# A change to a kernel

A Trainium2 kernel in Tile. Each change is traced through the code before it is run; then its result is given, and at the end why.

## The inputs

From the reference program:

~~~python
kernel_name = 'mk_xattn_ffn_d2_seqx_r4_82c9ed'
~~~

The reference program's inputs, by name, type and shape:

~~~text
x: float32 [16, 128, 512]
ctx_2048: float32 [16, 128, 512]
pos_BxS2: int32 [16, 128]
itok_BxS_4096_4607: int32 [16, 128]
L0_xattn_ln_w: float32 [512]
L0_xattn_ln_b: float32 [512]
L0_xattn_wq: float32 [2048, 512]
L0_xattn_wq_scale: float32 []
L0_xattn_q_in_scale: float32 [512]
L0_xattn_wqx: float32 [2048, 512]
L0_xattn_wqx_scale: float32 []
L0_xattn_qx_in_scale: float32 [512]
L0_xattn_wk: float32 [1024, 512]
L0_xattn_wk_scale: float32 []
L0_xattn_k_in_scale: float32 [512]
L0_xattn_wv: float32 [1024, 512]
L0_xattn_wv_scale: float32 []
L0_xattn_v_in_scale: float32 [512]
L0_xattn_w_kv_x: float32 [2048, 512]
L0_xattn_qln_w: float32 [128]
L0_xattn_qln_b: float32 [128]
L0_xattn_kln_w: float32 [128]
L0_xattn_kln_b: float32 [128]
L0_xattn_qxln_w: float32 [128]
L0_xattn_qxln_b: float32 [128]
L0_xattn_kxln_w: float32 [128]
L0_xattn_kxln_b: float32 [128]
L0_xattn_wproj: float32 [512, 4096]
L0_xattn_proj_w_scale: float32 []
L0_xattn_proj_in_scale: float32 []
L0_xattn_proj_smooth: float32 [4096]
L0_ffn_Wg: float32 [512, 8]
L0_ffn_w1: float32 [8, 512, 2048]
L0_ffn_w2: float32 [8, 2048, 512]
L1_xattn_Wq: float32 [2048, 512]
L1_xattn_Wk: float32 [512, 512]
L1_xattn_Wv: float32 [512, 512]
L1_xattn_Wo: float32 [512, 2048]
L1_xattn_q_norm_w: float32 [128]
L1_xattn_k_norm_w: float32 [128]
L1_ffn_router_w: float32 [8, 512]
L1_ffn_w1: float32 [8, 704, 512]
L1_ffn_w2: float32 [8, 512, 352]
~~~

## The kernel

This version passes the check below. Parts that the changes do not touch are left out, as marked.

~~~python
# ... lines 1 to 4 stand in the diff
from concourse import mybir
from concourse.ap import dram_disjoint_views
from concourse.masks import make_identity
from concourse._compat import with_exitstack
F32 = mybir.dt.float32
BF16 = mybir.dt.bfloat16
I32 = mybir.dt.int32
U32 = mybir.dt.uint32
U16 = mybir.dt.uint16
F32R = mybir.dt.float32r
AF = mybir.ActivationFunctionType
ALU = mybir.AluOpType
AX = mybir.AxisListType
PSUM = bass.MemoryType.PSUM
DRAM = bass.MemoryType.DRAM
P = 128
NB = 16
D = 512
NC = D // P
NH = 16
G0 = 8
G1 = 4
E = 8
SPAN = NB * P
CAP = 640
NBLK0 = CAP // P
SUMS = SPAN + CAP
FF0 = 2048
FF1 = 352
W_UNITS = 16
KEPT_UNITS = {"w1": 4, "w2": 6}
# ... lines 36 to 41 stand in the diff
SCALE = float(np.float32(1.0 / np.sqrt(128.0)))
TWO_PI = float(2.0 * np.pi)
TWO_PI_A = 6.28125
TWO_PI_B = float(np.float32(TWO_PI - TWO_PI_A))
TWO_PI_C = float(TWO_PI - TWO_PI_A - TWO_PI_B)
ROUND = 12582912.0
V_LNW, V_LNB, V_INS, V_SMOOTH, V_QLN, V_SCALARS, V_END = 0, 4, 8, 24, 56, 64, 70
QLN_W, QLN_B, KLN_W, KLN_B, QXLN_W, QXLN_B, KXLN_W, KXLN_B = range(V_QLN, V_QLN + 8)
S_WQ, S_WK, S_WV, S_WQX, S_PROJ_W, S_PROJ_IN = range(V_SCALARS, V_SCALARS + 6)
class InOrder:
    def __init__(self, tc, engine):
        self.tc, self.engine = tc, engine
    def __getattr__(self, name):
        call = getattr(self.engine, name)
        def emit(*args, **kwargs):
            return self.tc.keep_in_program_order(call(*args, **kwargs))
        return emit
class Engines:
    def __init__(self, tc, nc):
        self.tensor, self.vector = InOrder(tc, nc.tensor), InOrder(tc, nc.vector)
        self.scalar, self.gpsimd = InOrder(tc, nc.scalar), InOrder(tc, nc.gpsimd)
        self.sync = nc.sync
class Ops:
    def __init__(self, nc, tc, const):
        self.nc, self.tc, self.uid = nc, tc, 0
        self.ident = self.t(const, [P, P], F32, "ident")
        make_identity(nc, self.ident)
        self.ones = self.t(const, [P, P], F32, "ones")
        nc.gpsimd.memset(self.ones, 1.0)
        self.ones_b = self.t(const, [P, P], BF16, "ones_b")
        nc.gpsimd.memset(self.ones_b, 1.0)
        self.before_b = self.t(const, [P, P], BF16, "before_b")
        nc.gpsimd.affine_select(
            out=self.before_b, in_=self.ones_b, pattern=[[1, P]], compare_op=ALU.is_gt,
            fill=0.0, base=0, channel_multiplier=-1,
        )
        self.iota = self.t(const, [P, P], F32, "iota")
        nc.gpsimd.iota(
            self.iota, pattern=[[1, P]], base=0, channel_multiplier=0,
            allow_small_or_imprecise_dtypes=True,
        )
        self.tok = self.t(const, [P, NB], F32, "tok")
        nc.gpsimd.iota(
            self.tok, pattern=[[P, NB]], base=0, channel_multiplier=1,
            allow_small_or_imprecise_dtypes=True,
        )
        self.tok1 = self.t(const, [P, NB], F32, "tok1")
        nc.gpsimd.iota(
            self.tok1, pattern=[[P, NB]], base=1, channel_multiplier=1,
            allow_small_or_imprecise_dtypes=True,
        )
        self.mhalf = self.t(const, [P, 16], F32, "mhalf")
        nc.gpsimd.memset(self.mhalf, -0.5)
    def t(self, pool, shape, dt, tag, bufs=None):
        self.uid += 1
        return pool.tile(shape, dt, name=f"{tag}_{self.uid}", tag=tag, bufs=bufs)
    def rsqrt(self, out, in_):
        self.nc.gpsimd.tensor_tensor(out, in_, self.mhalf[:, : in_.shape[1]], ALU.pow)
    def ln_stats(self, pool, in_, eps):
        nc = self.nc
        st = self.t(pool, [P, 6], F32, "ln_st", 2)
        mv = self.t(pool, [P, 2], F32, "ln_mv", 2)
        nc.vector.bn_stats(st, in_)
        nc.vector.bn_aggr(mv, st)
        rs = self.t(pool, [P, 1], F32, "ln_rs", 2)
        nc.vector.tensor_scalar(rs, mv[:, 1:2], eps, None, ALU.add)
        return mv, rs
    def layernorm(self, pool, out, in_, eps):
        mv, rs = self.ln_stats(pool, in_, eps)
        self.rsqrt(rs, rs)
        self.nc.vector.tensor_scalar(out, in_, mv[:, 0:1], rs, ALU.subtract, ALU.mult)
    def transpose4(self, psum, in_, n=4):
        ps = self.t(psum, [P, n, P], F32, "tr")
        for c in range(n):
            self.nc.tensor.transpose(ps[:, c, :], in_[:, c * P : (c + 1) * P], self.ident)
        return ps
class Router:
    def __init__(self, ops, pool, x_dram, w, probs, hi_first, rows, turned):
        nc = ops.nc
        self.ops, self.pool, self.x_dram = ops, pool, x_dram
# ... lines 122 to 133 left out
        nc.vector.tensor_scalar(self.base, ops.iota[:, :E], float(SPAN), None, ALU.mult)
class Routing:
    def __init__(self, router, j, x, work, psum):
        self.r, self.j, self.x, self.work, self.psum = router, j, x, work, psum
    def tile(self, shape, dt, tag, bufs):
        return self.r.ops.t(self.work, shape, dt, tag, bufs)
# ... lines 140 to 150 left out
    def turn(self):
        self.ps = self.r.ops.transpose4(self.psum, self.xn)
    def turned(self):
        self.xT = self.tile([P, NC, P], F32, *self.r.turned)
        self.r.ops.nc.scalar.copy(self.xT, self.ps)
    def logits(self):
        r = self.r
        self.pl = r.ops.t(self.psum, [P, D], F32, "mm")
        for c in range(NC):
            r.ops.nc.tensor.matmul(
                self.pl[:, :E], self.xT[:, c, :], r.w[:, c, :], start=(c == 0), stop=(c == NC - 1)
# ... lines 162 to 183 left out
    def choice(self):
# ... lines 185 to 201 left out
        for k in range(2):
            nc.vector.tensor_scalar(
                oh[:, k, :], r.ops.iota[:, :E], ex[:, k : k + 1], None, ALU.is_equal
# ... lines 205 to 213 left out
    def ranks(self):
        ops = self.r.ops
        self.pp = ops.t(self.psum, [P, D], F32, "mm")
        ops.nc.tensor.matmul(self.pp[:, :E], ops.before_b, self.mask, start=True, stop=False)
        ops.nc.tensor.matmul(self.pp[:, :E], ops.ones_b, self.r.macc, start=False, stop=True)
    def slots(self):
# ... lines 220 to 234 left out
        si = self.tile([P, 3, 2], I32, "r_si", 2)
# ... lines 236 to 240 left out
    def parts(self):
        first, second = (1, 0) if self.r.hi_first else (0, 1)
        if not hasattr(self, "one"):
            self.one = self.tile([P, 2, P], F32R, "r_one", 1)
            self.two = self.tile([P, 2, 3 * P], F32R, "r_two", 1)
        return [[self.lohi[:, i, k : k + 1] for i in (first, second)] for k in range(2)]
    def onehots(self):
        r, nc, iota = self.r, self.r.ops.nc, self.r.ops.iota
        for k, (a, b) in enumerate(self.parts()):
            nc.vector.tensor_scalar(self.one[:, k, :], iota, a, None, ALU.is_equal)
            nc.vector.tensor_scalar(
                self.two[:, k, :P], iota, b, r.ops.tok1[:, self.j : self.j + 1], ALU.is_equal,
                ALU.mult,
            )
    def weighted(self):
        nc = self.r.ops.nc
        engine = nc.vector if self.j >= NB - 2 else nc.gpsimd
        for k, (_, b) in enumerate(self.parts()):
            for i in range(2):
                engine.tensor_scalar(
                    self.two[:, k, (i + 1) * P : (i + 2) * P], self.r.ops.iota, b,
                    self.halves[:, i, k : k + 1], ALU.is_equal, ALU.mult,
                )
    def entry(self):
        r = self.r
        self.pt = r.ops.t(self.psum, [P, D], F32, "mm")
        for k in range(2):
            r.ops.nc.tensor.matmul(
                self.pt[:, : 3 * P], self.one[:, k, :], self.two[:, k, :],
# ... lines 270 to 276 left out
def project(ops, psum, xT, w, cols):
    ps = ops.t(psum, [P, D], F32, "mm")
    for c in range(NC):
        ops.nc.tensor.matmul(
            ps, xT[:, c, :], w[:, c, cols], start=(c == 0), stop=(c == NC - 1)
        )
    return ps
# ... lines 284 to 287 left out
BANKS0 = {"mm": 3, "tr": 2, "sc": 1, "pv": 1, "po": 1}
# ... lines 289 to 291 left out
ORDER = (
# ... lines 293 to 318 left out
def heads(a):
    return a.rearrange("p (h d) -> p h d", d=P)
class Layer0:
    def __init__(self, ops, tc, args, x_dram, vec, router, small, wpool, work, dram, banks, kept_pool, ahead):
        self.plain, self.tc = ops.nc, tc
        self.kept_pool, self.ahead = kept_pool, ahead
        ops.nc = Engines(tc, ops.nc)
        nc, t = ops.nc, ops.t
        self.ops, self.args, self.x_dram, self.vec, self.router = ops, args, x_dram, vec, router
        self.wpool, self.work, self.banks = wpool, work, banks
# ... lines 329 to 332 left out
        self.rin = t(small, [P, 16], F32, "rin")
        nc.vector.reciprocal(self.rin, vec[:, V_INS : V_INS + 16])
        self.rsm = t(small, [P, 32], F32, "rsm")
        nc.vector.reciprocal(self.rsm, vec[:, V_SMOOTH : V_SMOOTH + 32])
        self.ws2 = t(small, [P, 4], F32, "ws2")
# ... lines 338 to 340 left out
        self.pscale = t(small, [P, 1], F32, "pscale")
# ... lines 342 to 345 left out
        self.lw = t(small, [P, 8], F32, "lw")
        for i, (col, scale, by) in enumerate((
# ... lines 348 to 350 left out
        )):
            s = 1.0 if scale is None else vec[:, scale : scale + 1]
            nc.vector.tensor_scalar(
                self.lw[:, i : i + 1], vec[:, col : col + 1], s, by, ALU.mult, ALU.mult
# ... lines 355 to 367 left out
    def place(self, quarter, what, dt):
        tag = self.places(what)
        self.units[tag] -= 1
        bufs = KEPT_UNITS.get(tag, W_UNITS)
        return self.ops.t(self.wpool if tag == "w" else self.kept_pool, [P, 2, D], dt, tag, bufs)
    def places(self, what):
        return {"k": "w1", "q0": "w2"}.get(what, "w")
    def pieces_of(self, quarter, what):
        n = NC if self.is_pair(quarter, what) else NC // 2
# ... lines 377 to 392 left out
    def mean(self, w):
        nc = self.ops.nc
        m = self.ops.t(self.wpool, [P, 4], F32, "mean", 8)
        nc.vector.tensor_reduce(m, heads(w), AX.X, ALU.add)
        nc.vector.tensor_scalar(m, m, 1.0 / P, None, ALU.mult)
        return m
    def centre(self, engine, w, m):
        engine.tensor_tensor(
            heads(w), heads(w), m.unsqueeze(2).to_broadcast([P, 4, P]), ALU.subtract
        )
    def prepare(self, quarter, what, i, centre=None):
        ops, nc, t = self.ops, self.ops.nc, self.ops.t
# ... lines 405 to 445 left out
        if ins is not None:
# ... lines 447 to 456 left out
    def find_low(self, quarter, what, i, raw, low):
        ops, nc, t, key = self.ops, self.ops.nc, self.ops.t, (quarter, what)
        made = {}
        def add():
            if key not in self.low:
                self.low[key] = t(self.wpool, [P, NC], F32, "low", 4)
# ... lines 463 to 466 left out
        def total():
            made["ps"] = t(self.banks, [P, D], F32, "mm")
            nc.tensor.matmul(made["ps"][:, :NC], ops.ones, self.low[key], start=True, stop=True)
        def say():
            made["sum"] = t(self.wpool, [P, 1], F32, "low_sum", 4)
            nc.vector.tensor_reduce(made["sum"], made["ps"][:, :NC], AX.X, ALU.add)
            made["any"] = t(self.wpool, [P, 1], I32, "low_any", 4)
            nc.vector.tensor_scalar(made["any"], made["sum"], 0.0, None, ALU.not_equal)
        def register():
            loads, values = self.plain.values_load_multi_w_load_instructions(
                made["any"][0:1, :], engines=(mybir.EngineType.PE,), min_val=0, max_val=1,
                skip_runtime_bounds_check_because="it is the result of a comparison",
            )
            for load in loads:
                self.tc.keep_in_program_order(load)
            self.any_low[key] = values[0]
        def added():
            add()
            self.adds[key] = self.adds.get(key, 0) + 1
            if self.adds[key] == NC:
# ... lines 487 to 502 left out
    def piece_step(self, name, n):
        step, slot = name[1], (name[2], n)
        if step == "l":
            first = self.raws and self.raws[0][0] == 0
            if self.raws and (name[2] == "a" or first or name[2] == "b" and n < 2 * NB):
# ... lines 508 to 517 left out
    def refill(self):
        seen = set()
        for piece in self.pieces:
# ... lines 521 to 523 left out
            plain = what == "v" and not pair
            if tag not in seen and self.units[tag] and (plain or piece in self.made):
# ... lines 526 to 533 left out
        if plain:
# ... lines 535 to 558 left out
    def project(self, n, xT, what):
        quarter = n // NB
        ops, nc = self.ops, self.ops.nc
        ps = ops.t(self.banks, [P, D], F32, "mm")
        pair = self.is_pair(quarter, what)
        ws = [(u, i) for u in self.weight(quarter, what) for i in range(2)]
        for at, (u, i) in enumerate(ws):
            c = at // 2 if pair else at
            nc.tensor.matmul(
                ps, xT[:, c, :], u[:, i, :], start=(at == 0), stop=(at == len(ws) - 1)
            )
        self.used(n, what)
        return ps
    def squares(self, ps):
# ... lines 573 to 575 left out
        for h in range(4):
            nc.scalar.activation(
                sq, ps[:, h * P : (h + 1) * P], AF.Square, accum_out=ss[:, h : h + 1]
# ... lines 579 to 585 left out
    def head_scale(self, ps, rs, tag):
        out = self.ops.t(self.work, [P, D], F32, tag, 1 if tag == "kn" else 2)
        self.ops.nc.vector.tensor_tensor(
            heads(out), heads(ps), rs.unsqueeze(2).to_broadcast([P, 4, P]), ALU.mult
        )
        return out
    def affine(self, pt, col, tag, bufs):
        out = self.ops.t(self.work, [P, 4, P], F32, tag, bufs)
        self.ops.nc.scalar.activation(
            out, pt, AF.Identity, bias=self.lw[:, col + 1 : col + 2],
            scale=self.lw[:, col : col + 1],
# ... lines 597 to 608 left out
    def load(self, n):
        ops, nc, t, work, s = self.ops, self.ops.nc, self.ops.t, self.work, self.at[n]
# ... lines 611 to 614 left out
        if QUARTERS[quarter][0] == 1:
            s["xk"] = t(work, [P, NC, P], F32, "xk", 2)
            nc.sync.dma_start(out=s["xk"], in_=self.args["ctxT"][b])
        else:
            s["xk"] = t(work, [P, NC, P], F32R, "xk", 2)
            self.fetch("k", b, s["xk"])
        if quarter in (1, 2):
            s["lnT"] = t(work, [P, NC, P], F32, "lnT", 2)
            nc.sync.dma_start(out=flat(s["lnT"]), in_=self.kept["lnT"][b])
        if quarter in (1, 3):
            s["xq"] = t(work, [P, NC, P], F32R, "xq", 3)
            self.fetch("q" if quarter == 3 else "qx", b, s["xq"])
    def load_v(self, n):
        ops, t, s = self.ops, self.ops.t, self.at[n]
        quarter, b = divmod(n, NB)
        if QUARTERS[quarter][0] == 1:
            s["xv"] = t(self.work, [P, NC, P], F32, "xv", 2)
            ops.nc.sync.dma_start(out=s["xv"], in_=self.args["ctxT"][b])
        else:
            s["xv"] = t(self.work, [P, NC, P], F32R, "xv", 2)
# ... lines 635 to 639 left out
        self.ops.nc.sync.dma_start(out=x, in_=old)
    def fetch(self, kind, b, out):
        self.ops.nc.sync.dma_start(out=flat(out).bitcast(F32), in_=self.kept[kind][b])
    def step(self, name, n):
        ops, nc, t, work = self.ops, self.ops.nc, self.ops.t, self.work
# ... lines 645 to 651 left out
        if name in STEP_NAMES:
            if quarter == 3:
                if name == "rn1":
                    s["job"] = Routing(self.router, b, s["xr"], work, self.banks)
# ... lines 656 to 679 left out
        elif name == "trK":
            s["k_tr"] = ops.transpose4(self.banks, s["kn"])
# ... lines 682 to 693 left out
        elif name == "xr":
            x = s["xr"]
            nc.vector.scalar_tensor_tensor(x, s["po"], self.pscale, x, ALU.mult, ALU.add)
            nc.sync.dma_start(out=self.x_dram[b], in_=x)
    def norm_step(self, name, b, s):
        ops, nc, t, vec, x = self.ops, self.ops.nc, self.ops.t, self.vec, s["x"]
# ... lines 700 to 706 left out
        elif name == "trX":
            s["x_tr"] = ops.transpose4(self.banks, x)
        else:
            lnT = s["lnT"] = t(self.work, [P, NC, P], F32, "lnT", 2)
            for c in range(NC):
                nc.scalar.activation(
                    lnT[:, c, :], s["x_tr"][:, c, :], AF.Identity,
# ... lines 714 to 717 left out
    def made_step(self, what, kind, b, s):
        ops, nc, t, work = self.ops, self.ops.nc, self.ops.t, self.work
        if what == "mul":
            y = s["y", kind] = t(work, [P, NC, P], BF16, "q_y", 2)
            i = 4 * KINDS.index(kind)
            nc.gpsimd.tensor_tensor(
                y, s["lnT"], self.rin[:, i : i + 4].unsqueeze(2).to_broadcast([P, NC, P]), ALU.mult
# ... lines 725 to 732 left out
        else:
            own = kind in ("q", "qx")
            out = t(work, [P, NC, P], F32R, "xq" if own else "z", 3 if own else 1)
# ... lines 736 to 739 left out
    def chunk_step(self, name, c, n, s):
        ops, nc, t, work = self.ops, self.ops.nc, self.ops.t, self.work
# ... lines 742 to 752 left out
        elif name == "trQ":
            s["q_tr", c] = ops.transpose4(self.banks, s["qn", c])
        elif name == "qT":
            s["qT", c] = self.affine(s["q_tr", c], 0 if half == 0 else 4, "qT", 1)
        elif name == "sc":
            sc = s["sc", c] = t(self.banks, [P, 4, P], F32, "sc")
# ... lines 759 to 779 left out
        elif name == "trP":
            s["p_tr", c] = ops.transpose4(self.banks, flat(s["p", c]))
# ... lines 782 to 784 left out
        elif name == "pv":
            pv = s["pv", c] = t(self.banks, [P, 4, P], F32, "pv")
# ... lines 787 to 791 left out
        elif name == "cy":
            y = s["cy", c] = t(work, [P, 4, P], BF16, "c_y", 2)
            h0 = first_head(quarter) + 4 * c
            for h in range(4):
                nc.scalar.activation(
                    y[:, h, :], s["pv", c][:, h, :], AF.Copy, scale=self.rsm[:, h0 + h : h0 + h + 1]
# ... lines 798 to 807 left out
        elif name == "po":
            if c == 0:
                s["po"] = t(self.banks, [P, D], F32, "po")
            ws = self.weight(quarter, f"p{c}")
            def add(h, i):
                nc.tensor.matmul(
                    s["po"], s["cq", c][:, h, :], ws[h][:, i, :],
# ... lines 815 to 817 left out
            with self.tc.If(self.any_low[quarter, f"p{c}"]):
# ... lines 819 to 853 left out
    def run(self):
        lags = dict(ORDER)
        last = max(lag for name, lag in ORDER if name[0] != "W")
        left = {}
        self.start()
        for period in range(4 * NB + lags["xr"]):
# ... lines 860 to 868 left out
            for at, (name, lag) in enumerate(ORDER):
# ... lines 870 to 887 left out
            for n in range(period - last + 1):
# ... lines 889 to 893 left out
        self.ops.nc = self.plain
def layer0_attention(ops, tc, args, x_dram, vec, router, kept_pool, ahead):
    with ExitStack() as ctx:
        small = ctx.enter_context(tc.tile_pool(name="a_small", bufs=1))
        wpool = ctx.enter_context(tc.tile_pool(name="a_w", bufs=1))
        work = ctx.enter_context(tc.tile_pool(name="a_work", bufs=1))
        dram = ctx.enter_context(tc.tile_pool(name="a_dram", bufs=1, space=DRAM))
        psum = ctx.enter_context(tc.tile_pool(name="a_ps", bufs=1, space=PSUM))
        class Banks:
            def tile(self, shape, dt, name, tag, bufs=None):
                return psum.tile(shape, dt, name=name, tag=tag, bufs=BANKS0[tag])
        Layer0(
            ops, tc, args, x_dram, vec, router, small, wpool, work, dram, Banks(), kept_pool, ahead
# ... lines 907 to 917 left out
def slot_rows(ops, pool, tokens, n, of=0, tag="e"):
# ... lines 919 to 921 left out
    source = t(pool, [P, n], I32, f"{tag}_source")
# ... lines 923 to 926 left out
    nc.vector.tensor_scalar(empty, ids, 0.0, behind, ALU.is_lt, ALU.mult)
    if of:
        part = t(pool, [P, n // of, of], F32, "e_part")
        nc.vector.tensor_scalar(
            part, ops.iota[:, :of].unsqueeze(1).to_broadcast([P, n // of, of]),
            float(NBLK0 - 1), float(P), ALU.min, ALU.mult,
        )
        there = t(pool, [P, n], F32, "e_there")
        nc.vector.tensor_scalar(there, ids, 0.0, None, ALU.is_lt)
        nc.vector.tensor_tensor(part, part, there.rearrange("p (e b) -> p e b", b=of), ALU.mult)
        nc.vector.tensor_tensor(empty, empty, part.rearrange("p e b -> p (e b)"), ALU.add)
    target = t(pool, [P, n], I32, f"{tag}_target")
# ... lines 939 to 950 left out
def rope_tables(ops, args, pool, nw, rope_dram):
    nc, t = ops.nc, ops.t
    H = P // 2
    posi = t(pool, [P, 2, NB], I32, "posi")
# ... lines 955 to 962 left out
    def batch(b):
# ... lines 964 to 978 left out
        for k, (i, w) in enumerate(((0, kw), (1, kw), (1, qw))):
# ... lines 980 to 988 left out
def weights0(ops, args, pool, e, f):
    w1 = ops.t(pool, [P, NC, 256], F32, "w1", KEPT_UNITS["w1"])
    ops.nc.sync.dma_start(out=w1, in_=args["f0_w1"][e, f])
    w2 = ops.t(pool, [P, 2, D], F32, "w2", KEPT_UNITS["w2"])
    ops.nc.sync.dma_start(out=w2, in_=args["f0_w2"][e, f])
    return w1, w2
class Experts0:
    SLICES = FF0 // P
    GROUP = 4
    FULL = NBLK0 - 1
    def __init__(
        self, ops, tc, args, router, x_dram, sum_dram, small, work, psum, kept_pool, zero, begun
    ):
        self.plain, self.tc = ops.nc, tc
        ops.nc = Engines(tc, ops.nc)
        self.ops, self.args, self.work, self.psum = ops, args, work, psum
# ... lines 1005 to 1007 left out
        self.source, self.target = slot_rows(ops, small, self.table[:, :P], P, SPAN // P)
        self.views = dram_disjoint_views(sum_dram, NBLK0)
        self.mark = sum_dram[SUMS - 1 :, :]
        self.xT, self.g, self.h, self.rest, self.outs = {}, {}, {}, {}, {}
        self.w = begun
        self.h_last = ops.t(psum, [P, self.GROUP, P], F32, "hl")
        self.o_last = ops.t(psum, [P, D], F32, "ol")
        ops.nc.vector.memset(self.h_last, 0.0)
        ops.nc.vector.memset(self.o_last, 0.0)
        used = ops.t(small, [P, E], I32, "used")
        last = self.table[:, :P].rearrange("p (e b) -> p e b", e=E)[:, :, self.FULL]
        ops.nc.vector.tensor_scalar(used, last, 0.0, None, ALU.is_gt)
        loads, self.used = self.plain.values_load_multi_w_load_instructions(
            used[0:1, :], engines=(mybir.EngineType.PE,), min_val=0, max_val=1,
            skip_runtime_bounds_check_because="it is the result of a comparison",
        )
        for i in loads:
            tc.keep_in_program_order(i)
    def column(self, e, b):
        return e * (SPAN // P) + b
    def fetch(self, e, b):
        g = self.g[e, b] = self.ops.t(self.work, [P, D], F32, "g", 3)
        col = self.column(e, b)
        gather(self.ops, g, self.x_dram, self.source[:, col : col + 1])
    def turn(self, e, b):
        if b == 0:
            self.xT[e] = self.ops.t(self.work, [P, NC, CAP], F32, "xT", 2)
        ps = self.ops.transpose4(self.psum, self.g.pop((e, b)))
        self.ops.nc.vector.tensor_copy(self.xT[e][:, :, b * P : (b + 1) * P], ps)
    def inner(self, ps, e, k, s):
        w1, at = self.w[e, k // 2][0], k % 2 * P
        for c in range(NC):
            self.ops.nc.tensor.matmul(
                ps, w1[:, c, at : at + P], self.xT[e][:, c, s],
                start=(c == 0), stop=(c == NC - 1),
# ... lines 1043 to 1048 left out
    def first(self, e, k):
# ... lines 1050 to 1052 left out
        ps = self.ops.t(self.psum, [P, n], F32, "h")
        self.inner(ps, e, k, slice(0, n))
        hT = self.h[e, k] = self.ops.t(self.work, [P, n], F32, "hT", 4)
        self.ops.nc.scalar.activation(hT, ps, AF.Relu)
    def second(self, e, *slices):
        if slices[0] == 0:
            self.outs[e] = [self.ops.t(self.psum, [P, D], F32, f"o{b}") for b in range(self.FULL)]
        for b, out in enumerate(self.outs[e]):
# ... lines 1061 to 1064 left out
    def last(self, e, group, before):
        g = self.GROUP
        with self.tc.If(self.used[e]):
            if before is not None:
                for i in range(g):
                    self.outer(self.o_last, e, before * g + i, self.rest[e, before][:, i, :])
            if group is not None:
# ... lines 1072 to 1074 left out
        if group is not None:
# ... lines 1076 to 1082 left out
    def result(self, e, b, out):
        nc = self.ops.nc
        y = self.ops.t(self.work, [P, D], F32, "y", 5)
        col = self.column(e, b)
        weight = self.table[:, P + col : P + col + 1]
# ... lines 1088 to 1091 left out
        scatter_add(self.ops, self.views[b], self.target[:, col : col + 1], y)
    def run(self, extra):
# ... lines 1094 to 1098 left out
        for i, (e, k) in enumerate(steps):
            self.first(e, k)
# ... lines 1101 to 1103 left out
            if at == self.GROUP - 1:
                self.last(e, group, group - 1 if group else None)
            if e and k == 0:
                self.last(e - 1, None, groups - 1)
# ... lines 1108 to 1116 left out
        self.last(E - 1, None, groups - 1)
        self.ops.nc = self.plain
def layer0_experts(ops, tc, args, router, x_dram, sum_dram, small, kept_pool, zero, begun, extra):
    with ExitStack() as ctx:
        work = ctx.enter_context(tc.tile_pool(name="b_work", bufs=1))
        psum = ctx.enter_context(tc.tile_pool(name="b_ps", bufs=1, space=PSUM))
        job = Experts0(
            ops, tc, args, router, x_dram, sum_dram, small, work, psum, kept_pool, zero, begun
# ... lines 1125 to 1148 left out
class Layer1:
# ... lines 1150 to 1155 left out
    def __init__(self, ops, args, x_rows, w, rope_dram, router, out, first, work, banks):
        self.ops, self.args, self.x_rows, self.rope_dram = ops, args, x_rows, rope_dram
        self.first = first
        self.wq, self.wk, self.wv, self.wo = w
        self.router, self.out, self.work, self.banks = router, out, work, banks
        self.at = [{} for _ in range(NB)]
    def load_first(self, b):
        t, nc, s = self.ops.t, self.ops.nc, self.at[b]
        s["cT"] = t(self.first, [P, NC, P], F32, "cT", 2)
        nc.sync.dma_start(out=s["cT"], in_=self.args["ctxT"][b])
        s["rp"] = t(self.first, [P, 3, 2, P], F32, "rp", 3)
        nc.sync.dma_start(out=s["rp"].rearrange("p i s h -> p (i s h)"), in_=self.rope_dram[b])
    def load_x(self, b, tag, bufs):
        s = self.at[b]
        pool = self.first if tag == "xn" else self.work
        s[tag] = self.ops.t(pool, [P, D], F32, tag, bufs)
        self.ops.nc.sync.dma_start(out=s[tag], in_=self.x_rows[b])
    def step(self, name, b):
        s = self.at[b]
        if name in STEP_NAMES:
            if name == "rn1":
                s["job"] = Routing(self.router, b, s["xr"], self.work, self.banks)
# ... lines 1178 to 1186 left out
    def token_step(self, name, b, s):
        ops, nc, t = self.ops, self.ops.nc, self.ops.t
# ... lines 1189 to 1198 left out
        elif name == "trX":
            s["x_tr"] = ops.transpose4(self.banks, s["xn"])
        elif name == "hT":
            s["hT"] = t(self.work, [P, NC, P], F32, "hT", 2)
            nc.scalar.copy(s["hT"], s["x_tr"])
        else:
            nc.vector.tensor_tensor(s["xr"], s["xr"], s["po"], ALU.add)
            nc.sync.dma_start(out=self.out[b * P : (b + 1) * P, :], in_=s["xr"])
    def rotation(self, name, s, key, i):
        ops, nc, t, work = self.ops, self.ops.nc, self.ops.t, self.work
        H = P // 2
        if name == "sq":
            sq = t(work, [P, P], F32, "rms_sq", 2)
            ss = s["ss", key] = t(work, [P, 4], F32, "rms_ss", 4)
            for h in range(4):
                nc.scalar.activation(
                    sq, s["ps", key][:, h * P : (h + 1) * P], AF.Square,
# ... lines 1216 to 1221 left out
        elif name == "n":
            n = s["n", key] = t(work, [P, 4, P], F32, "qn", 2)
            nc.vector.tensor_tensor(
                n, heads(s["ps", key]), s["rs", key].unsqueeze(2).to_broadcast([P, 4, P]), ALU.mult
# ... lines 1226 to 1242 left out
        elif name == "tr":
            s["tr", key] = ops.transpose4(self.banks, flat(s["a", key]))
    def key_step(self, name, r, b, s):
        ops, nc, t = self.ops, self.ops.nc, self.ops.t
        src = s["hT"] if r and name in ("Kp", "Vp") else s["cT"]
        if name == "Kp":
            s["ps", "k", r] = project(ops, self.banks, src, self.wk, slice(0, D))
        elif name == "Vp":
            s["vp", r] = project(ops, self.banks, src, self.wv, slice(0, D))
# ... lines 1252 to 1255 left out
        elif name == "KT":
            if "kT" not in s:
                s["kT"] = t(self.work, [P, G1, 2 * P], F32, "kT", 3)
            nc.scalar.copy(s["kT"][:, :, r * P : (r + 1) * P], s["tr", ("k", r)])
        else:
            if name == "Ksq":
                s["ps", ("k", r)] = s["ps", "k", r]
            self.rotation(name[1:], s, ("k", r), r)
    def query_step(self, name, c, s):
        ops = self.ops
        if name == "p":
            s["ps", c] = project(ops, self.banks, s["hT"], self.wq, slice(c * D, (c + 1) * D))
        elif name == "T":
            s["qT", c] = ops.t(self.work, [P, 4, P], F32, "qT", 2)
            ops.nc.scalar.copy(s["qT", c], s["tr", c])
        else:
            self.rotation(name, s, c, 2)
    def chunk_step(self, name, c, b, s):
        ops, nc, t, work = self.ops, self.ops.nc, self.ops.t, self.work
        what, i = name[:2], int(name[2]) if len(name) > 2 else 0
        if what == "sc":
            sc = s["sc", c, i] = t(self.banks, [P, 2, 2 * P], F32, "sc")
# ... lines 1278 to 1289 left out
            for h in range(2):
                nc.scalar.activation(
                    s["p", c][:, 2 * i + h, :], s["sc", c, i][:, h, :], AF.Exp,
                    bias=s["nm", c, i][:, h : h + 1], scale=1.0,
                    accum_out=s["sm", c][:, 2 * i + h : 2 * i + h + 1],
                )
        elif what == "pn":
            rs = t(work, [P, 4], F32, "sm_rs", 2)
            nc.vector.reciprocal(rs, s["sm", c])
            for h in range(4):
                p = s["p", c][:, h, :]
                nc.vector.tensor_scalar(p, p, rs[:, h : h + 1], None, ALU.mult)
        elif what == "Pt":
            pp = s["pp", c, i] = t(self.banks, [P, 4, P], F32, "tr")
            for h in range(4):
                nc.tensor.transpose(
                    pp[:, h, :], s["p", c][:, h, i * P : (i + 1) * P], ops.ident
                )
        elif what == "PT":
            if ("pT", c) not in s:
                s["pT", c] = t(work, [P, 2, 4, P], F32, "pT", 2)
            copy = nc.vector.tensor_copy if i else nc.scalar.copy
            copy(s["pT", c][:, i], s["pp", c, i])
        elif what == "pv":
            pv = s["pv", c] = t(self.banks, [P, 4, P], F32, "pv")
            for r in range(2):
                nc.tensor.matmul(
                    pv, s["v"][:, r, c * P : (c + 1) * P], s["pT", c][:, r],
                    start=(r == 0), stop=(r == 1),
                )
        elif what == "oT":
            s["oT", c] = t(work, [P, 4, P], F32, "oT", 2)
            nc.scalar.copy(s["oT", c], s["pv", c])
        else:
            if c == 0:
                s["po"] = t(self.banks, [P, D], F32, "po")
            for h in range(4):
                nc.tensor.matmul(
                    s["po"], s["oT", c][:, h, :], self.wo[:, 4 * c + h, :],
                    start=(c == 0 and h == 0), stop=(c == 3 and h == 3),
                )
    def run(self):
        lags = dict(ORDER1)
        last = max(lags.values())
        for b in range(2):
            self.load_first(b)
        for name, b in self.AHEAD:
            self.step(name, b)
        for period in range(NB + last):
            for b, call in (
                (period - lags["Kp0"] + 1, self.load_first),
                (period - lags["xr"] + 1, lambda b: self.load_x(b, "xr", 3)),
            ):
                if 0 <= b < NB and (call != self.load_first or b >= 2):
                    call(b)
            for name, lag in ORDER1:
                if 0 <= period - lag < NB and (name, period - lag) not in self.AHEAD:
                    self.step(name, period - lag)
            if period >= last:
                self.at[period - last].clear()
def layer1_attention(ops, tc, args, x_rows, w, rope_dram, router, out, first):
    with ExitStack() as ctx:
        work = ctx.enter_context(tc.tile_pool(name="c_work", bufs=1))
        psum2 = ctx.enter_context(tc.tile_pool(name="c_ps", bufs=2, space=PSUM))
        psum1 = ctx.enter_context(tc.tile_pool(name="c_ps1", bufs=1, space=PSUM))
        class Banks:
            def tile(self, shape, dt, name, tag, bufs=None):
                pool = psum1 if tag in ("pv", "po") else psum2
                return pool.tile(shape, dt, name=name, tag=tag)
        scheduled, ops.nc = ops.nc, Engines(tc, ops.nc)
        Layer1(ops, args, x_rows, w, rope_dram, router, out, first, work, Banks()).run()
        ops.nc = scheduled
class Blocks1:
    def __init__(self, ops, tc, args, router, x_dram, out, small, work, psum):
        self.ops, self.tc, self.args, self.router = ops, tc, args, router
        self.x_dram, self.out, self.work, self.psum = x_dram, out, work, psum
        nc, t = ops.nc, ops.t
        self.w = t(small, [P, E, FW], F32, "e_w")
        self.load(0)
        self.at = [{} for _ in range(NBLK1)]
        self.tables(small)
    def load(self, e):
        nc, rows = self.ops.nc, slice(e * P, (e + 1) * P)
        nc.sync.dma_start(out=self.w[:, e, :FW1], in_=self.args["f1_w1"][rows, :])
        nc.sync.dma_start(out=self.w[:, e, FW1:], in_=self.args["f1_w2"][rows, :])
    def load_rest(self, s):
        self.ops.nc.vector.tensor_copy(self.w[:, 1, 0:1], s["g"][:, 0:1])
        for e in range(1, E):
            self.load(e)
    def slots(self, small, which, n, tag):
        nc, table = self.ops.nc, self.router.table
        ps = self.ops.t(self.psum, [P, D], F32, "po")
        for i in range(2):
            nc.tensor.matmul(
                ps[:, i * P : i * P + n], table[:, i * P : (i + 1) * P], which,
                start=True, stop=True,
            )
        source, target = slot_rows(self.ops, small, ps[:, :n], n, tag=tag)
        weight = self.ops.t(small, [P, n], F32, f"{tag}_weight")
        nc.vector.tensor_copy(weight, ps[:, P : P + n])
        return source, target, weight
    def tables(self, small):
        ops, nc, t, router = self.ops, self.ops.nc, self.ops.t, self.router
        iota = ops.iota
        n = SPAN // P
        self.block0 = self.slots(small, ops.ident[:, 0:1], 1, "e0")
        self.gather(0, self.at[0])
        pc = t(self.psum, [P, D], F32, "po")
        nc.tensor.matmul(pc[:, :E], ops.ones_b, router.macc, start=True, stop=True)
        count = t(small, [P, E], F32, "count")
        nc.vector.tensor_scalar(count, pc[:, :E], 1.0, None, ALU.max)
        step = t(small, [P, n], F32, "step")
        nc.vector.tensor_scalar(step, iota[:, :n], float(P), None, ALU.mult)
        cmp = t(small, [P, E, n], F32, "cmp")
        nc.vector.tensor_tensor(
            cmp, count.unsqueeze(2).to_broadcast([P, E, n]),
            step.unsqueeze(1).to_broadcast([P, E, n]), ALU.is_gt,
        )
        blocks = t(small, [P, E], F32, "blocks")
        nc.vector.tensor_reduce(blocks, cmp, AX.X, ALU.add)
        end = t(small, [P, E], F32, "end")
        nc.vector.tensor_copy(end[:, 0:1], blocks[:, 0:1])
        for e in range(1, E):
# ... lines 1413 to 1418 stand in the diff
        cmpj = t(small, bj, F32, "cmpj")
        nc.vector.tensor_tensor(
            cmpj, iota[:, :NBLK1].unsqueeze(2).to_broadcast(bj),
            end.unsqueeze(1).to_broadcast(bj), ALU.is_ge,
        )
        eb = t(small, [P, NBLK1], F32, "eb")
        nc.vector.tensor_reduce(eb, cmpj, AX.X, ALU.add)
        nc.vector.tensor_scalar(eb, eb, float(E - 1), None, ALU.min)
        self.col = t(small, [P, NBLK1], I32, "e_col")
        nc.vector.tensor_scalar(self.col, eb, float(FW), None, ALU.mult)
        nc.vector.tensor_tensor(
            cmpj, iota[:, :E].unsqueeze(1).to_broadcast(bj),
            eb.unsqueeze(2).to_broadcast(bj), ALU.is_equal,
        )
        nc.vector.tensor_tensor(cmpj, cmpj, first.unsqueeze(1).to_broadcast(bj), ALU.mult)
        place = t(small, [P, NBLK1], F32, "place")
        nc.vector.tensor_reduce(place, cmpj, AX.X, ALU.add)
        nc.vector.tensor_tensor(place, iota[:, :NBLK1], place, ALU.subtract)
        nc.vector.scalar_tensor_tensor(place, eb, float(n), place, ALU.mult, ALU.add)
        pick = t(small, [P, NBLK1], F32, "pick")
        nc.vector.tensor_scalar(pick, place, ops.tok[:, 0:1], None, ALU.is_equal)
        self.blocks = self.slots(small, pick, NBLK1, "e")
    def column(self, i, j):
        return self.blocks[i][:, j : j + 1] if j else self.block0[i]
    def gather(self, j, s):
# ... lines 1444 to 1474 stand in the diff
    def product(self, j, s):
        self.ops.nc.vector.scalar_tensor_tensor(
            s["act"], s["act"], self.column(2, j), s["h", 1], ALU.mult, ALU.mult
# ... lines 1478 to 1487 stand in the diff
        nc.scalar.copy(s["aT"][:, 0:2, :], s["a_tr"][:, 0:2, :])
# ... lines 1489 to 1499 stand in the diff
    def add(self, j, s):
        scatter_add(self.ops, self.out, self.column(1, j), s["y"])
    def run(self):
        self.plain, self.ops.nc = self.ops.nc, Engines(self.tc, self.ops.nc)
        order = (
            (self.gather, 0), (self.register, 2), (self.first, 3, 0), (self.turn_act, 4),
            (self.turned_act, 4), (self.gate, 3), (self.first, 3, 1), (self.product, 3),
            (self.turn, 2), (self.turned, 2), (self.second, 4), (self.result, 4), (self.add, 4),
        )
        for period in range(NBLK1 + 4):
            for step, lag, *more in order:
                j = period - lag
                if 0 <= j < NBLK1:
                    step(j, self.at[j], *more)
                    if j == 0 and step == self.turned:
                        self.load_rest(self.at[2])
        self.ops.nc = self.plain
def layer1_experts(ops, tc, args, router, x_dram, out):
    with ExitStack() as ctx:
        small = ctx.enter_context(tc.tile_pool(name="d_small", bufs=1))
        work = ctx.enter_context(tc.tile_pool(name="d_work", bufs=1))
        psum = ctx.enter_context(tc.tile_pool(name="d_ps", bufs=2, space=PSUM))
        Blocks1(ops, tc, args, router, x_dram, out, small, work, psum).run()
@with_exitstack
def xattn_moe_two_layers(ctx: ExitStack, tc: tile.TileContext, args, out):
    nc = tc.nc
    const = ctx.enter_context(tc.tile_pool(name="const", bufs=1))
    dram = ctx.enter_context(tc.tile_pool(name="dram", bufs=1, space=DRAM))
    ops = Ops(nc, tc, const)
    t = ops.t
    vec = t(const, [P, V_END], F32, "vec")
    nc.sync.dma_start(out=vec, in_=args["vec"])
    wr = t(const, [P, 2, NC, E], F32, "wr")
    nc.sync.dma_start(out=wr[:, 0], in_=args["wg"])
    nc.sync.dma_start(out=wr[:, 1], in_=args["router"])
    nw = t(const, [P, 2 * P], F32, "nw")
    nc.sync.dma_start(out=nw, in_=args["norms"])
    x0_dram = t(dram, [SPAN, D], F32, "x0_dram")
    x1_dram = t(dram, [SPAN, D], F32, "x1_dram")
    x_dram = t(dram, [SUMS, D], F32, "x_dram")
    x_rows = [x_dram[b * P : (b + 1) * P, :] for b in range(NB)]
    rope_dram = [t(dram, [P, 6 * P], F32, f"rope{b}") for b in range(NB)]
    rpool0 = ctx.enter_context(tc.tile_pool(name="r0", bufs=1))
    rpool1 = ctx.enter_context(tc.tile_pool(name="r1", bufs=1))
    router0 = Router(ops, rpool0, x0_dram, wr[:, 0], True, False, ("xn", 2), ("lnT", 2))
    router1 = Router(ops, rpool1, x1_dram, wr[:, 1], False, True, ("r_xn", 1), ("r_xT", 1))
    kept = ExitStack()
    kept_pool = kept.enter_context(tc.tile_pool(name="kept", bufs=1, side="right"))
    begun = {}
    zero = []
    def begin_experts():
        for f in range(AHEAD0):
            begun[0, f] = weights0(ops, args, kept_pool, 0, f)
    ahead = {
        2 * NB: lambda: zero.append(rows_behind(ops, kept_pool, x_dram, out)),
        4 * NB + 2: begin_experts,
    }
    layer0_attention(ops, tc, args, x_rows, vec, router0, kept_pool, ahead)
    with tc.tile_pool(name="c_w", bufs=1) as wpool:
        wq = t(wpool, [P, NC, NH * P], F32, "c_wq")
        wk = t(wpool, [P, NC, D], F32, "c_wk")
        wv = t(wpool, [P, NC, D], F32, "c_wv")
        wo = t(wpool, [P, NH, D], F32, "c_wo")
        def ahead(work):
            loads = [(wk, args["Wk"]), (wv, args["Wv"])]
            for c in range(4):
                s = slice(c * D, (c + 1) * D)
                loads.append((wq[:, :, s], args["Wq"][:, :, s]))
            for c in range(4):
                h = slice(4 * c, 4 * c + 4)
                loads.append((wo[:, h, :], args["Wo"][:, h, :]))
            calls = rope_tables(ops, args, work, nw, rope_dram)
            def load(to, source):
                ops.nc.vector.memset(to[:, 0:1, 0:1], 0.0)
                nc.sync.dma_start(out=to, in_=source)
            return calls + [lambda a=a: load(*a) for a in loads]
        layer0_experts(
            ops, tc, args, router0, x0_dram, x_dram, wpool, kept_pool, zero[0], begun, ahead
        )
        kept.close()
        layer1_attention(
            ops, tc, args, x_rows, (wq, wk, wv, wo), rope_dram, router1, out, wpool
        )
    layer1_experts(ops, tc, args, router1, x1_dram, out)
def _layouts(i):
    f = np.ascontiguousarray
    def rows(w):
        return f(w.T.reshape(w.shape[1] // P, P, w.shape[0]).transpose(1, 0, 2))
    def cols(v):
        return v.reshape(-1, P).T
    vec = [cols(i["L0_xattn_ln_w"]), cols(i["L0_xattn_ln_b"])]
    vec += [cols(i[f"L0_xattn_{n}_in_scale"]) for n in ("q", "k", "v", "qx")]
    vec.append(cols(i["L0_xattn_proj_smooth"]))
    vec += [
        cols(i[f"L0_xattn_{n}_{s}"]) for n in ("qln", "kln", "qxln", "kxln") for s in ("w", "b")
    ]
    for n in ("wq_scale", "wk_scale", "wv_scale", "wqx_scale", "proj_w_scale", "proj_in_scale"):
        vec.append(np.broadcast_to(i[f"L0_xattn_{n}"].reshape(1, 1), (P, 1)))
    norms = np.concatenate([i["L1_xattn_q_norm_w"], i["L1_xattn_k_norm_w"]])
    pos = np.stack([i["pos_BxS2"].T, i["itok_BxS_4096_4607"].T], axis=1)
    steps = np.arange(0, P, 2, dtype=np.float32) / np.float32(P)
    inv_freq = np.float32(1.0) / np.power(np.float32(10000.0), steps)
    w2 = i["L1_ffn_w2"].transpose(0, 2, 1)
    w2 = np.concatenate([w2, np.zeros((E, 3 * P - FF1, D), w2.dtype)], axis=1)
    return {
        "x": f(i["x"].reshape(SPAN, D)),
        "ctxT": f(i["ctx_2048"].reshape(NB, P, NC, P).transpose(0, 3, 2, 1)),
# ... lines 1607 to 1617 left out
        "f0_w1": f(i["L0_ffn_w1"].reshape(E, NC, P, 8, 256).transpose(0, 3, 2, 1, 4)),
# ... lines 1619 to 1624 left out
        "f1_w1": f(
            i["L1_ffn_w1"].transpose(0, 2, 1).reshape(E, NC, P, 2 * FF1)
            .transpose(0, 2, 1, 3).reshape(E * P, NC * 2 * FF1)
# ... lines 1628 to 1630 left out
def kernel(**inputs):
    import concourse.bacc as bacc
    from concourse.bass_utils import run_bass_kernel_spmd
# ... lines 1634 to 1644 left out
~~~

## The check

Each version is built for the chip and then run in the instruction-level simulator with its race detector on. The run must end, and the outputs must be finite and agree with the reference within bounds. A version can fail by a data race, a semaphore race, a deadlock, NaN or inf, wrong values, a read of memory that it has not written, or a refusal by the build. The simulator fills memory that was never written with NaN and refuses most reads of bytes that still belong to an earlier tile. Tile gives a tile its slot at its first write; tiles of one tag take their slots in the order in which the code first writes them, while other ready work may be reordered; a deadlock over slots is found when the kernel is built. The race detector takes semaphore waits and drains, with what follows from them, as order. Queue order serves between TensorE's matmuls and transposes, except in the row-tile case below; on another engine it does not order a compute instruction's write after an earlier compute instruction's read, whatever the distance. It also counts as data races, when nothing orders them, two engines on one PSUM bank and 32-partition quadrant, reads included; two matmuls from different row tiles of one tiling mode into one bank and quadrant; and two Pool instructions in which different Q7 cores both read or both write the same 16 partitions, the cores being counted from each operand's start partition. A wait on an engine's compute instruction covers its earlier compute instructions. Most reads of SBUF or PSUM bytes last written under another tensor's name are refused, padding included.

## Change 1, to the kernel above

~~~diff
--- before.py
+++ after.py
@@ -1,4 +1,4 @@
-from contextlib import ExitStack
+from contextlib import ExitStack, nullcontext
 import numpy as np
 import concourse.bass as bass
 import concourse.tile as tile
@@ -36,6 +36,7 @@
 AHEAD0 = 3
 RAW_BUFS = 4
 NBLK1 = (2 * SPAN + E * (P - 1)) // P
+BRANCH1 = 34
 FW1 = NC * 2 * FF1
 FW = FW1 + 3 * D
 FP8_MAX = 448.0
@@ -1413,6 +1414,10 @@
             nc.vector.tensor_tensor(
                 end[:, e : e + 1], end[:, e - 1 : e], blocks[:, e : e + 1], ALU.add
             )
+        self.needed = t(small, [P, NBLK1], I32, "needed")
+        nc.vector.tensor_scalar(
+            self.needed, iota[:, :NBLK1], end[:, E - 1 : E], None, ALU.is_lt
+        )
         first = t(small, [P, E], F32, "first")
         nc.vector.tensor_tensor(first, end, blocks, ALU.subtract)
         bj = [P, NBLK1, E]
@@ -1444,31 +1449,42 @@
         if "g" not in s:
             s["g"] = self.ops.t(self.work, [P, D], F32, "g", 4)
             gather(self.ops, s["g"], self.x_dram, self.column(0, j))
+    def value(self, tile, j, last):
+        loads, values = self.plain.values_load_multi_w_load_instructions(
+            tile[0:1, j : j + 1], engines=(mybir.EngineType.PE,), min_val=0, max_val=last,
+            skip_runtime_bounds_check_because="block j is of one of the first j + 1 experts",
+        )
+        for i in loads:
+            self.tc.keep_in_program_order(i)
+        return values[0]
+    def there(self, s):
+        return self.tc.If(s["needed"]) if "needed" in s else nullcontext()
     def register(self, j, s):
         last = min(j, E - 1)
-        loads, values = self.plain.values_load_multi_w_load_instructions(
-            self.col[0:1, j : j + 1], engines=(mybir.EngineType.PE,), min_val=0,
-            max_val=last * FW,
-            skip_runtime_bounds_check_because="block j is of one of the first j + 1 experts",
-        )
-        for i in loads:
-            self.tc.keep_in_program_order(i)
-        s["col"] = values[0]
+        if j >= BRANCH1:
+            s["needed"] = self.value(self.needed, j, 1)
+        s["col"] = self.value(self.col, j, last * FW)
         s["w"] = self.w[:, : last + 1, :].rearrange("p e f -> p (e f)")
     def columns(self, s, k, at, n):
         return s["w"][:k, bass.ds(s["col"] + at, n)]
     def turn(self, j, s):
-        s["x_tr"] = self.ops.transpose4(self.psum, s["g"])
+        s["x_tr"] = self.ops.t(self.psum, [P, NC, P], F32, "tr")
+        with self.there(s):
+            for c in range(NC):
+                self.ops.nc.tensor.transpose(
+                    s["x_tr"][:, c, :], s["g"][:, c * P : (c + 1) * P], self.ops.ident
+                )
     def turned(self, j, s):
         s["xT"] = self.ops.t(self.work, [P, NC, P], F32, "xT", 2)
         self.ops.nc.vector.tensor_copy(s["xT"], s["x_tr"])
     def first(self, j, s, k):
         ps = s["h", k] = self.ops.t(self.psum, [P, FF1], F32, f"h{k}")
-        for c in range(NC):
-            self.ops.nc.tensor.matmul(
-                ps, s["xT"][:, c, :], self.columns(s, P, (2 * c + k) * FF1, FF1),
-                start=(c == 0), stop=(c == NC - 1),
-            )
+        with self.there(s):
+            for c in range(NC):
+                self.ops.nc.tensor.matmul(
+                    ps, s["xT"][:, c, :], self.columns(s, P, (2 * c + k) * FF1, FF1),
+                    start=(c == 0), stop=(c == NC - 1),
+                )
     def gate(self, j, s):
         s["act"] = self.ops.t(self.work, [P, FF1], F32, "act", 2)
         self.ops.nc.scalar.activation(s["act"], s["h", 0], AF.Silu)
@@ -1478,10 +1494,11 @@
         )
     def turn_act(self, j, s):
         py = s["a_tr"] = self.ops.t(self.psum, [P, 4, P], F32, "tr")
-        for c, n in enumerate((P, P, FF1 - 2 * P)):
-            self.ops.nc.tensor.transpose(
-                py[:n, c, :], s["act"][:, c * P : c * P + n], self.ops.ident
-            )
+        with self.there(s):
+            for c, n in enumerate((P, P, FF1 - 2 * P)):
+                self.ops.nc.tensor.transpose(
+                    py[:n, c, :], s["act"][:, c * P : c * P + n], self.ops.ident
+                )
     def turned_act(self, j, s):
         nc, rest = self.ops.nc, FF1 - 2 * P
         s["aT"] = self.ops.t(self.work, [P, 3, P], F32, "aT", 2)
@@ -1489,11 +1506,12 @@
         nc.vector.tensor_copy(s["aT"][:rest, 2, :], s["a_tr"][:rest, 2, :])
     def second(self, j, s):
         s["po"] = self.ops.t(self.psum, [P, D], F32, "po")
-        for c, n in enumerate((P, P, FF1 - 2 * P)):
-            self.ops.nc.tensor.matmul(
-                s["po"], s["aT"][:n, c, :], self.columns(s, n, FW1 + c * D, D),
-                start=(c == 0), stop=(c == 2),
-            )
+        with self.there(s):
+            for c, n in enumerate((P, P, FF1 - 2 * P)):
+                self.ops.nc.tensor.matmul(
+                    s["po"], s["aT"][:n, c, :], self.columns(s, n, FW1 + c * D, D),
+                    start=(c == 0), stop=(c == 2),
+                )
     def result(self, j, s):
         s["y"] = self.ops.t(self.work, [P, D], F32, "y", 3)
         self.ops.nc.scalar.copy(s["y"], s["po"])
~~~

### Trace

1. The hunks, in order.
- Import: adds `nullcontext`.
- `BRANCH1 = 34`: a new constant, compared with the block index `j`.
- `tables`: new SBUF tile `needed`, `[P, NBLK1]` I32, pool `d_small`, written by one VectorE `tensor_scalar`.
- `value`, `there`, `register`: one more PE register load for `j >= 34`; `there` gives `tc.If(s["needed"])` or `nullcontext()`.
- `turn`: `transpose4` written out; PSUM tag `"tr"`, four transposes under `there`.
- `first`: matmuls into PSUM tags `h0`, `h1` under `there`.
- `turn_act`: three transposes into tag `"tr"` under `there`.
- `second`: matmuls into tag `"po"` under `there`.

2. Which blocks branch? `NBLK1 = (2*2048 + 8*127) // 128 = 5112 // 128 = 39`. Blocks 0 to 33 keep `nullcontext()` and emit what they emitted before. Blocks 34 to 38 branch, five `If` each (`turn`, `first` twice, `turn_act`, `second`), 25 in all.

3. Is `needed` legal and written before its read? `tensor_scalar(self.needed, iota[:, :NBLK1], end[:, E-1:E], None, ALU.is_lt)` reads 39 of the 128 columns of `iota` and a `[P, 1]` F32 pointer scalar. Both lie in SBUF from partition 0. The I32 result is 0 or 1, which fits `max_val=1`. `end[:, 7:8]` is written by the last trip, `e = 7`, of the loop just above. The load reads `needed[0:1, j:j+1]`, columns 34 to 38, all inside the write. The tile adds 156 bytes a partition before padding.

4. Is the value there when `there` asks? In `order`, `register` has lag 2 and stands second; `turn` has lag 2 and stands ninth. For block 34 both fall in period 36, `register` first. `first` follows in period 37, `turn_act` and `second` in period 38. `value` uses `self.plain`, set on the first line of `run`. The load goes to the PE alone, and every instruction inside the branches is a TensorE one, so the condition reaches the engine that branches. `needed` of block j is live from period j+2 to j+4, so at most three such registers are held beside the `col` values.

5. Do the PSUM counts move? Tags `tr`, `h0`, `h1`, `po` at `bufs=2`: `tr` and `po` are 2048 bytes a partition, `h` is 352*4 = 1408 padded to a bank. That is 8 banks of 8, as before; the rewritten `turn` asks for the same shape and tag as `transpose4`. Slots turn as before at build time: in period p `a_tr` of block p-4 comes first, then `x_tr` of block p-2, each read out in the same period by `turned_act` and `turned`. No cycle over slots appears in this order.

6. When is a branch not taken? `end[7]` is the sum over experts of `blocks`, the count of steps 0, 128, ... that `count` exceeds, so ceil(count/128) with count at least 1. The counts add to 2*2048 = 4096 when every token picks two experts. The total is then at least 32 and at most 39. Block 38 is needed only if `38 < end[7]`, a total of 39. That needs 39*128 - 4096 = 896 empty rows over 8 experts, 112 each on average out of at most 127, so each expert's last block would hold about 16 rows on average. With remainders spread evenly the empty rows come to about 8*64 = 512, a total near 36. The inputs are not printed, but a skip of block 38, and probably of 37 and 36, is the expected case.

7. Who writes `x_tr` in a skipped block? The tile is made by `s["x_tr"] = self.ops.t(self.psum, [P, NC, P], F32, "tr")`, with its own name through `uid`. Its only writers are the four transposes inside `with self.there(s):`. The reader, `tensor_copy(s["xT"], s["x_tr"])` in `turned`, is outside any `If` and is unchanged. Take a total of 36 and block 36, period 38: `turn_act` of block 34 writes `a_tr` into one `tr` slot, `turned_act` reads it, `turn` of block 36 branches over its transposes, and `turned` reads all 2048 bytes a partition of `x_tr`. Those bytes were last written as an earlier `tr` tile, the `x_tr` of block 35 or an `a_tr`. The check refuses most reads of bytes last written under another tensor's name.

8. Does any line give these tiles a write outside the branch? `Experts0` shows the form that closes this: `h_last` and `o_last` are made once and get `memset(self.h_last, 0.0)` and `memset(self.o_last, 0.0)` before any `tc.If(self.used[e])`, so the readers after a skipped branch find bytes written under the tile's own name. `Blocks1` makes a fresh tile for every block, and the diff adds no memset and no `Else`. The suspicion of step 7 stands.

9. The other readers have the same gap. For a skipped block j, period j+3: `gate` reads `s["h", 0]` on ScalarE and `product` reads `s["h", 1]` on VectorE, with the matmuls of `first` skipped. Period j+4: `turned_act` reads `s["a_tr"]` on both engines, and `result` does `scalar.copy(s["y"], s["po"])`. Each reads a slot that holds an earlier tile. All come one or two periods after `turned` of the same block, in period j+2.

10. Accumulation flags in a taken block: each `If` of `first` and `second` holds a whole group, `start=(c == 0)` to `stop`. The Trainium skill, page "PSUM — Partial Sum Buffer", states that the first matmul of a group clears the written-bits of its bank and overwrites, so a taken block does not depend on what a skipped one left. As `needed` falls from 1 to 0 once along j, no taken block follows a skipped one.

11. Orders around the branches. An `If` is scheduled as one unit and Tile generates the semaphores; no wait is removed by the diff. How the builder gives a slot to a tile whose first write lies inside an `If`, the Trainium skill does not say, and the printed lines do not decide it. The bodies of `slot_rows` and `scatter_add`, which decide where the rows of an empty block land, are partly left out; they act in period j+4, later than step 7.

12. Weighing. First in rank is the unconditional read of `x_tr` in `turned` for the first skipped block. It happens on every schedule once the block total is below 39, which step 6 makes very likely. The reads of step 9 are the same fault, met later. A build refusal or slot deadlock over tiles first written inside an `If` would come earlier, but no printed line shows it. Wrong values through stale `po` would come only after the refused read. The forecast is that the build succeeds and the simulator stops at the VectorE copy out of a `tr` slot that still holds another tile's data.

Verdict before the run: it reads memory that it has not written, or goes out of bounds (chance of passing: 10 in 100).

### Result

The version read memory that it had not written, or went out of bounds.

~~~text
RuntimeError: Attempt to read data for psum tensor tr_7835_28842 (id: 2012) accessed memory that's potentially conflicting with
  - tr_7826_28795 (line 98, id: 2007)
~~~

## Trying a fix

Steps 7 to 9 found this. The refused tensor `tr_7835_28842` fits an `x_tr` written only under `there`; `tr_7826_28795` fits the slot's previous `x_tr`. `a_tr`, both `h` tiles and `po` share the gap. Each needs an unconditional write under its own name, which `there` can supply.

~~~diff
--- before.py
+++ after.py
@@ -1458,6 +1458,9 @@
             self.tc.keep_in_program_order(i)
         return values[0]
-    def there(self, s):
-        return self.tc.If(s["needed"]) if "needed" in s else nullcontext()
+    def there(self, s, out):
+        if "needed" not in s:
+            return nullcontext()
+        self.ops.nc.vector.memset(out, 0.0)
+        return self.tc.If(s["needed"])
     def register(self, j, s):
         last = min(j, E - 1)
@@ -1470,5 +1473,5 @@
     def turn(self, j, s):
         s["x_tr"] = self.ops.t(self.psum, [P, NC, P], F32, "tr")
-        with self.there(s):
+        with self.there(s, s["x_tr"]):
             for c in range(NC):
                 self.ops.nc.tensor.transpose(
@@ -1480,5 +1483,5 @@
     def first(self, j, s, k):
         ps = s["h", k] = self.ops.t(self.psum, [P, FF1], F32, f"h{k}")
-        with self.there(s):
+        with self.there(s, ps):
             for c in range(NC):
                 self.ops.nc.tensor.matmul(
@@ -1495,5 +1498,5 @@
     def turn_act(self, j, s):
         py = s["a_tr"] = self.ops.t(self.psum, [P, 4, P], F32, "tr")
-        with self.there(s):
+        with self.there(s, py):
             for c, n in enumerate((P, P, FF1 - 2 * P)):
                 self.ops.nc.tensor.transpose(
@@ -1507,5 +1510,5 @@
     def second(self, j, s):
         s["po"] = self.ops.t(self.psum, [P, D], F32, "po")
-        with self.there(s):
+        with self.there(s, s["po"]):
             for c, n in enumerate((P, P, FF1 - 2 * P)):
                 self.ops.nc.tensor.matmul(
~~~

Each of the 25 branches gets a VectorE memset of its whole PSUM tile before the `If`, so a skipped block reads zeros under its own name and its `y` is zero. Taken groups overwrite through `start`. No bank is added, and every earlier reader of a slot precedes the memset in code order. The risk left is the order from memset to a ScalarE reader when the branch is skipped; `Experts0` relies on the same form, so passing is likely. Chance of passing: 84 in 100.

The patched version passed the check.

The run confirms that the build accepts the memsets and that reads after skipped branches pass; no chip run was made. The patch cures the fault, as skipped blocks read zeros. In taken blocks too, TensorE waits for a memset. An `Else` was not tried. The printed transposes pass no `start`. "`Experts0` relies on the same form" guesses at left-out readers; its memsets run once.

## Why change 1 failed

The deciding rule is the check's, shown by the message: most reads of bytes last written under another tensor's name are refused, this one among them. Before the change, unconditional transposes and matmuls wrote every fresh tile ahead of its readers, such as `tensor_copy(s["xT"], s["x_tr"])`.

Likely only the checker objects to the old bytes themselves: the Trainium skill, page "PSUM — Partial Sum Buffer", states that unwritten bytes keep their old, readable data. Where an empty block's rows land is decided in left-out lines.

The trace in hindsight. Step 7 decided it, with step 8 finding no write outside the branch. One detail of step 6 is false: "at most 127" empty rows; an expert without tokens is raised to one block by `ALU.max` and has 128. The bound of 39 holds. Its total "near 36" was a guess about unprinted inputs; the count of tiles made between the two that the message names points to block 37 or 38, likely, as `gather` makes no tile after period 38. The result settles step 11's doubt: the build accepted tiles first written inside an `If`. The reads of step 9 were not reached in the failing run; in the patched version each has a memset under its own tile's name. Step 11's remark on empty rows rested on left-out lines, and its timing is false for `slot_rows`: `tables` calls it through `slots`, before `run` starts the periods; only `scatter_add` acts in period j+4.

To carry over. When a change puts a tile's only writers inside `tc.If`, check each reader left outside the branch: a tile made fresh per trip has no bytes under its own name on a skipped trip.
